# A change to a kernel

A Trainium2 kernel in raw Bass. Each change is traced through the code before it is run; then its result is given, and at the end why.

## The inputs

The reference program's inputs, by name, type and shape:

~~~text
x: float32 [625, 1024]
src: int32 [20000]
dst: int32 [20000]
edge_type_2: int32 [20000]
edge_type_8: int32 [20000]
L0_gnn_ln_weight: float32 [1024]
L0_gnn_W_rel: float32 [2, 1024, 286]
L0_gnn_W_root: float32 [1024, 286]
L0_gnn_conv_bias: float32 [286]
L0_gnn_wo_weight: float32 [286, 1024]
L1_gnn_weight: float32 [8, 1024, 1024]
L1_gnn_root: float32 [1024, 1024]
L1_gnn_bias: float32 [1024]
L1_gnn_w_gate: float32 [2048, 1024]
L1_gnn_b_gate: float32 [1024]
~~~

## The kernel

This version passes the check below. Parts that the changes do not touch are left out, as marked.

~~~python
import math
from contextlib import ExitStack
import concourse.bass as bass
from concourse import mybir
ALU = mybir.AluOpType
ACT = mybir.ActivationFunctionType
AX = mybir.AxisListType
F32 = mybir.dt.float32
BF16 = mybir.dt.bfloat16
F16 = mybir.dt.float16
I32 = mybir.dt.int32
RMAX = bass.bass_isa.ReduceOp.max
P = 128
NODES, D = 625, 1024
NT = -(-NODES // P)
NPAD = NT * P
TAIL = NODES - (NT - 1) * P
EVEN = TAIL // 16 * 16
DC = D // P
HALF = D // 2
F = 286
FC = -(-F // P)
FPAD = FC * P
FREST = F - (FC - 1) * P
R0, R1 = 2, 8
# ... lines 26 to 32 left out
QUAD = 32
# ... lines 34 to 63 left out
U_W0, U_WO, U_ROOT, U_REL = 0, 1, 2, 4
F3 = (1 + R0) * F
FH = F3 // 2
# ... lines 67 to 69 left out
FB = HALF // 2
KB = DC // 2
# ... lines 72 to 81 left out
def build(nc, x_d, src_d, dst_d, t2_d, t8_d, lnw_d, wrel_d, wroot_d, cb_d, wo_d,
          w1_d, root_d, b1_d, wg_d, bg_d, out_d):
    with ExitStack() as ctx:
# ... lines 85 to 88 left out
        def sem(name):
            return ctx.enter_context(nc.semaphore(name))
# ... lines 91 to 93 left out
        xT = sb("xT", [P, 2, DC, NPAD], F16)
# ... lines 95 to 98 left out
        vec = sb("vec", [P, D], F32)
# ... lines 100 to 130 left out
        stats_end = sb("stats_end", [P, 4, 6], F32)
# ... lines 132 to 137 left out
        cz = sb("cz", [P, 2, NT], F32)
        ci = sb("ci", [P, 4], F32)
# ... lines 140 to 205 left out
        zx = [p_mem[:, s * w_p:(s + 1) * w_p].rearrange("p (t f) -> p t f", t=NT) for s in range(2)]
# ... lines 207 to 212 left out
        sc_f, rows_f = sc[:, :, :].bitcast(F32), rows[:, :, :, :].bitcast(F32)
        psP = ps("psP", [P, NT, 512], F32)
# ... lines 215 to 270 left out
        wsum_ready = sem("wsum_ready")
        max_ready = sem("max_ready")
        asum_ready = sem("asum_ready")
# ... lines 274 to 279 stand in the diff
        stot_ready = sem("stot_ready")
        s_hi = sem("s_hi")
        s_lo = sem("s_lo")
# ... lines 283 to 306 left out
        y_factors = sem("y_factors")
        cy_ready = sem("cy_ready")
# ... lines 309 to 313 left out
        wo_added = sem("wo_added")
# ... lines 315 to 321 left out
        root_full = sem("root_full")
        p_hi = sem("p_hi")
        root_done = sem("root_done")
# ... lines 325 to 332 left out
        z_full = sem("z_full")
# ... lines 334 to 337 left out
        diff_ready = sem("diff_ready")
# ... lines 339 to 341 left out
        def unit_weights(i):
            st, hi, lo = flat_weights(i)
            c = FC if i == U_WO else DC
            return [v.rearrange("p (c f) -> p c f", c=c) for v in (st, hi, lo)]
        def flat_weights(i):
# ... lines 347 to 349 left out
            n = FC * D
            return st_mem[:, wo_at:wo_at + n], sp_mem[:, 8192:8192 + n], sp_mem[:, 12288:12288 + n]
        def stage_of(i, slot):
            return root_stage if isinstance(i, int) and i == U_ROOT else stage[:, slot, :]
        def raw_block(i, slot, k, f):
            v = stage_of(i, slot).rearrange("p (c f) -> p c f", c=DC)
            return v[:, k * KB:(k + 1) * KB, f * FB:(f + 1) * FB]
# ... lines 357 to 368 left out
        def scale_col(i, slot):
            return i if i <= U_WO else 2 + slot
# ... lines 371 to 374 left out
            return 2 * -(-P * (t + 1) // (BATCH * PAIR)) + 4
        def agg0_bank(n):
            return psA[:, n, :] if n < 2 else psP[:, 2 + n % 3, :]
# ... lines 378 to 383 stand in the diff
            return 2 * t + h
        REL = U_REL
        def slot_load(i):
            return 16 * ((i + 1) // 2)
# ... lines 388 to 399 left out
        def w0_load(engine, a, n, v):
            part = slice(W0_PARTS[a][0], W0_PARTS[a][1])
            engine.dma_start(unit_weights(U_W0)[0][:, part, n * F:(n + 1) * F],
                             by_chunk(v)[:, part, :]).then_inc(w0_loaded[a], 16)
        def store_end(engine, r0, r1, h):
            r, cols = (NT - 1) * P, slice(h * HALF, (h + 1) * HALF)
            engine.dma_start(out_d[r + r0:r + r1, cols], x[r0:r1, NT - 1, cols]).then_inc(out_stored, 16)
        @block.sync
        def _(sp):
# ... lines 409 to 426 left out
            def turn_x(t):
                for a, ready in ((0, x_hi), (1, x_lo)):
                    sp.wait_ge(ready, t)
                    sp.dma_start_transpose(xT[:, a, :, t * P:(t + 1) * P], x_rows[:, a, :]).then_inc(xT_ready[t], 16)
# ... lines 431 to 434 left out
            sp.dma_start(st_wo[:, 0:FC - 1, :], by_chunk(wo_d[0:(FC - 1) * P, :])).then_inc(stage_full[1], 16)
            for q in range(3):
                sp.dma_start(st_wo[q * QUAD:q * QUAD + FREST, FC - 1, :], wo_d[(FC - 1) * P:F, :]).then_inc(wo_tail_loaded, 16)
# ... lines 438 to 440 left out
            sp.dma_start(stage_of(U_ROOT, 0).rearrange("p (c f) -> p c f", c=DC),
                         by_chunk(root_d[:, 0:HALF])).then_inc(stage_full[0], 16)
            sp.wait_ge(xT_ready[NT - 1], 32)
            sp.dma_start(vec[:, :], b1_d.partition_broadcast(P)).then_inc(bias_loaded, 16)
            sp.wait_ge(wo_lo, FC)
            load(U_ROOT + 1, 1, by_chunk(root_d[:, HALF:D]))
            sp.wait_ge(agg0_full, NT * R0)
# ... lines 448 to 450 left out
            for t in range(NT):
# ... lines 452 to 455 left out
                for a, ready in ((0, x1_hi), (1, x1_lo)):
                    sp.wait_ge(ready, t + 1)
                    sp.dma_start_transpose(xT[:, a, :, t * P:(t + 1) * P], x1_rows[:, t, a, :]).then_inc(x1T_ready[t], 16)
# ... lines 459 to 463 left out
            for h in range(2):
                load(U_GX + h, h, by_chunk(wg_d[D:2 * D, h * HALF:(h + 1) * HALF]))
            sp.wait_ge(p_lo, 5 * 2 * R1)
            sp.dma_start(vec[:, :], bg_d.partition_broadcast(P)).then_inc(gate_bias_loaded, 16)
            load(U_GU, 0, by_chunk(wg_d[0:D, 0:HALF]))
            load(U_GU + 1, 1, by_chunk(wg_d[0:D, HALF:D]))
# ... lines 470 to 489 left out
        def _(pool):
# ... lines 491 to 494 left out
            def unit_max(i, slot, parts=4):
                pool.wait_ge(wsum_ready, 4 * (i - U_ROOT) + 5 if parts == 4 else 1)
                pool.sem_inc(pool_turns, 1)
                nc.gpsimd.partition_all_reduce(ar[:, slot, 0:parts], am[:, slot, 0:parts], P, RMAX).then_inc(max_ready, 1)
            pool.wait_ge(w0_sums, DC // 2 + 2)
            pool.sem_inc(pool_turns, 1)
            nc.gpsimd.partition_all_reduce(ar0[:, :], am0[:, :], P, RMAX).then_inc(max_ready, 1)
# ... lines 502 to 507 stand in the diff
        @block.scalar
        def _(act):
            act.dma_start(lnw[:, :], lnw_d.rearrange("(c p) -> c p", p=P)).then_inc(lnw_loaded, 16)
            for r in range(R0):
# ... lines 512 to 516 left out
            def square_x(t):
# ... lines 518 to 521 left out
                nc.scalar.activation(std[:, 0, t:t + 1], ss[:, t:t + 1], ACT.Sqrt, bias=eps[:, least:least + 1],
                                     scale=1.0 / (D * gain * gain)).then_inc(rms_std_ready, 1)
            def x_high(t):
# ... lines 525 to 529 left out
                nc.scalar.activation(x_rows[:, 0, :], x[:, t, :], ACT.Copy, scale=rstd[:, 0, t:t + 1]).then_inc(x_hi, 1)
            def spread_keys(n, types, bank, gathered):
                act.wait_ge(keys_gathered, gathered)
                nc.scalar.activation(key_spread[:, :, types],
                                     psP[:, bank, 0:NWIN].unsqueeze(2).broadcast_to([P, NWIN, n]),
                                     ACT.Copy).then_inc(keys_spread, 1)
            def split_hi():
                for g in range(2):
                    act.wait_ge(turned, g + 1)
                    nc.scalar.activation(xT[:, 0, 4 * g:4 * g + 4, 0:P],
                                         psA[:, g, :].rearrange("p (c n) -> p c n", c=4),
                                         ACT.Copy, scale=X_GAIN).then_inc(turned_hi, 1)
            def wo_sum():
                act.wait_ge(stage_full[1], slot_load(U_WO))
                nc.scalar.activation(wo_land, flat_weights(U_WO)[0], ACT.Abs, accum_out=am[:, 1, 0:1]).then_inc(wsum_ready, 1)
            def wo_high():
                act.wait_ge(scale_step, 4 * U_WO + 4)
                act.wait_ge(w_used, 1)
                st, hi, _ = unit_weights(U_WO)
                for c in range(FC):
                    nc.scalar.activation(hi[:, c, :], st[:, c, :], ACT.Copy,
                                         scale=sc_f[:, scale_col(U_WO, 1), 2:3]).then_inc(wo_hi, 1)
            def weight_sum(i, slot, loads, parts=range(4)):
                act.wait_ge(stage_full[slot], loads)
                st = stage_of(i, slot)
                for n in parts:
                    part = slice(n * KB * FB, (n + 1) * KB * FB)
                    if isinstance(i, int) and i < U_REL:
                        act.wait_ge(w_used, 1 + slot)
                        land = sp_mem[:, (8 * slot + n) * KB * FB:(8 * slot + n + 1) * KB * FB]
                    else:
                        act.wait_ge(wsum_ready, 4 * (i - U_ROOT) + n + 1)
                        land = p_land
                        if not (isinstance(i, int) and i < U_REL + 2):
                            land = dump[:, :]
                    nc.scalar.activation(land, st[:, part], ACT.Abs,
                                         accum_out=am[:, slot, n:n + 1]).then_inc(wsum_ready, 1)
            def raw_high(i, slot, blocks=range(4)):
                act.wait_ge(scale_step, 4 * i + 4)
                for n in blocks:
                    k, f = RAW[n]
                    b = weight_blocks(i) + n
                    if i >= U_GU:
                        act.wait_ge(prod, STEPS * (SEVEN - 1) + b % RING_W + 1)
                    nc.scalar.activation(split_block(b % RING_W, 0), raw_block(i, slot, k, f), ACT.Copy,
                                         scale=sc_f[:, scale_col(i, slot), 2:3]).then_inc(whi_ready, 1)
            def step_high(j, slot, n, first=False):
                if first:
                    act.wait_ge(root_full, NT if n < 4 else 2 * NT)
# ... lines 579 to 582 left out
                nc.scalar.activation(split_block(n, 0), step_block(REL, slot, n), ACT.Copy,
                                     scale=sc_f[:, scale_col(REL, slot), 2:3]).then_inc(whi_ready, 1)
# ... lines 585 to 596 left out
            def q_high(t, h):
                act.wait_ge(q_full, 2 * t + h + 1)
                src, cols = ((psA[:, 0, F:FH], slice(0, FH - F)), (psA[:, 1, 0:FH], slice(FH - F, F3 - F)))[h]
                nc.scalar.activation(q_part[0][:, t, cols], src, ACT.Copy, scale=PROD_GAIN).then_inc(q_hi, 1)
# ... lines 601 to 608 left out
            def w0_high(*chunks):
                for c in chunks:
                    nc.scalar.activation(hi0[:, c, :], st0[:, c, :], ACT.Copy, scale=w0_scale[:, c:c + 1]).then_inc(w0_hi, 1)
# ... lines 612 to 624 left out
            spread_keys(R0, slice(R1, REL_ALL), 3, 2)
# ... lines 626 to 650 left out
            def elu_exponential(t):
                act.wait_ge(agg0_done, R0 * t + R0)
                nc.scalar.activation(elu_tmp[:, t, :], acc0[:, t, 0:F], ACT.Exp, bias=eps[:, 2:3]).then_inc(elu_exp, 1)
            def y_high(t):
                act.wait_ge(y_turned, t + 1)
# ... lines 656 to 662 stand in the diff
                nc.scalar.activation(acc0[:, t, 0:F], elu_tmp[:, t, :], ACT.Identity, bias=y_shift[:, t:t + 1],
                                     scale=rows_f[:, 0, 2, t:t + 1]).then_inc(y_ready, 1)
            elu_exponential(0)
            elu_exponential(1)
# ... lines 667 to 684 stand in the diff
                                     bias=eps[:, 1:2] if k else eps[:, 3:4]).then_inc(ln_std[k], 1)
            def x1_apply(t):
                act.wait_ge(ln_factors, 2 * t + 2)
                nc.scalar.activation(x[:, t, :], x[:, t, :], ACT.Identity, bias=shift[:, t:t + 1],
                                     scale=rstd[:, 1, t:t + 1]).then_inc(x1_ready, 1)
            def x1_high(t):
                act.wait_ge(y_turned, NT)
                act.wait_ge(x1_ready, t + 1)
                nc.scalar.activation(x1_rows[:, t, 0, :], x[:, t, :], ACT.Copy, scale=X1_GAIN).then_inc(x1_hi, 1)
            for t in range(NT):
                ln_deviation(0, t)
                if t == 0:
                    y_high(NT - 1)
                x1_apply(t)
                x1_high(t)
                if t == 2 or t == 3:
                    weight_sum(U_ROOT + 1, 1, slot_load(U_ROOT + 1), parts=(2 * t - 4, 2 * t - 3))
            raw_high(U_ROOT + 1, 1)
            weight_sum(U_REL, 0, slot_load(U_REL))
# ... lines 704 to 710 left out
            weight_sum(U_REL + 1, 1, slot_load(U_REL + 1))
            act.wait_ge(stot_ready, 4)
            act.wait_ge(root_full, 2 * NT)
            nc.scalar.activation(xT[:, 0, 0:KB, 2 * P:4 * P], s_tot[3], ACT.Copy).then_inc(s_hi, 1)
# ... lines 715 to 717 left out
            def bank(n):
                return psP[:, n, :].rearrange("p (t f) -> p t f", t=2)
            def rel_step(j, slot, loads, settled=True, sums_first=False):
                hi = p_part[slot][0]
                def high(dst, src, gain=1.0):
                    nc.scalar.activation(dst, src, ACT.Copy, scale=gain).then_inc(p_hi, 1)
                act.wait_ge(prod, STEPS * j + 1)
                nc.scalar.activation(p1_tmp, bank(0), ACT.Copy, scale=PROD1_GAIN).then_inc(p1_ready, 1)
# ... lines 726 to 762 left out
            def gate_first(h):
# ... lines 764 to 770 left out
                nc.scalar.activation(zx[h][:, 2:4, 0:FB], bank(0), ACT.Copy,
                                     scale=gate_f[:, h:h + 1]).then_inc(p1_ready, 1)
# ... lines 773 to 779 left out
            def u_high(t):
                nc.scalar.activation(us[:, 0, t, :], u[:, t, :], ACT.Copy, scale=rows_f[:, 1, 2, t:t + 1]).then_inc(us_hi, 1)
# ... lines 782 to 794 left out
            for t in range(NT):
                if t:
                    act.wait_ge(out_factors, 2 * t)
                    nc.scalar.activation(x[:, t - 1, :], x[:, t - 1, :], ACT.Identity, bias=shift[:, t - 1:t],
                                         scale=rstd[:, 2, t - 1:t]).then_inc(out_ready, 1)
# ... lines 800 to 804 left out
        def _(pe):
            pe.wait_ge(ident_ready, P // QUAD)
# ... lines 807 to 846 left out
            def product(out, lhs, i, t, cols, part):
                _, hi, lo = unit_weights(i)
# ... lines 849 to 853 left out
            def packed_product(out, t, cols):
                _, hi, lo = unit_weights(U_WO)
# ... lines 856 to 860 left out
            def raw_product(out, lhs, i, t):
                s0 = weight_blocks(i) % RING_W
                out = out.rearrange("p (k f) -> p k f", k=2)
                for c in range(DC):
                    s, cols = s0 + 2 * (c // KB), slice(c % KB * FB, (c % KB + 1) * FB)
                    for a, b, first in ((0, 0, c == 0), (0, 1, False), (1, 0, False)):
                        last = nc.tensor.matmul(out, lhs[:, a, c, bass.ts(t, P)], wsplit[:, s:s + 2, b, cols],
                                                start=first, stop=(c == DC - 1 and a == 1))
                return last
# ... lines 870 to 915 left out
            gather(psP[:, 4, 0:NWIN], DST64, KEY8).then_inc(keys_gathered, 1)
            gather(psP[:, 3, 0:NWIN], DST64, KEY2).then_inc(keys_gathered, 1)
            pe.wait_ge(wrong_ready, 2)
            nc.tensor.matmul(psP[0:1, 2, 0:RUN + KT], ones[0:EP, :], wrong, start=True, stop=True).then_inc(wrong_counted, 1)
# ... lines 920 to 930 left out
            degrees = psC[:, 0:(R1 + R0) * NT].rearrange("p (r t) -> p r t", t=NT)
# ... lines 932 to 937 left out
            def degrees8(r0, r1):
                for r in range(r0, r1):
                    degree(r, cnt8[:, r, :, :]).then_inc(deg_full, 1)
            pe.wait_ge(q_full, 2 * NT)
            pe.sem_inc(w_used, 1)
            with pe.If(wrong_order >= 1):
                pe.wait_ge(win_copied, BANKS + 4)
# ... lines 945 to 952 stand in the diff
                    for s in range(NT):
                        if n == 0 and s == NT - 1:
                            pe.wait_ge(q_done, 3 * NT + 3)
                        for a in range(2):
                            last = nc.tensor.matmul(agg0_bank(n)[:, 0:F], cnt2[:, r, s, t * P:(t + 1) * P],
                                                    q_part[a][:, s, r * F:(r + 1) * F],
                                                    start=(s == 0 and a == 0), stop=(s == NT - 1 and a == 1))
                    last.then_inc(agg0_full, 1)
            def turn_y(t):
# ... lines 962 to 964 left out
                for c in range(FC - 1):
                    nc.tensor.transpose(psA[:, t % 2, c * P:(c + 1) * P], acc0[:, t, c * P:(c + 1) * P], ident[:, :])
                nc.tensor.transpose(psA[0:3 * QUAD, t % 2, (FC - 1) * P:FPAD],
                                    acc0[:, t, (FC - 1) * P:(FC - 1) * P + 3 * QUAD], ident[:, :]).then_inc(y_turned, 1)
            WO_FREE = {NT: (wo_added, 1), NT + 1: (wo_added, 2), NT + 2: (y_lo, 4), NT + 3: (y_lo, 5), NT + 4: (wo_added, 3)}
            def wo_product(t):
                if t == 0:
                    pe.wait_ge(wo_lo, FC)
                else:
                    pe.wait_ge(agg0_done, NT * R0)
                pe.wait_ge(y_hi, t + 1)
                pe.wait_ge(y_lo, t + 1)
                for h in range(2):
                    n = 2 * t + h
                    if n in WO_FREE:
                        pe.wait_ge(*WO_FREE[n])
                    packed_product(wo_bank(n), t, slice(h * HALF, (h + 1) * HALF)).then_inc(wo_full, 1)
# ... lines 982 to 990 stand in the diff
            pe.wait_ge(lnwT_ready, 1)
            for r in range(R0):
                last = degree(R1 + r, cnt2[:, r, :, :])
# ... lines 994 to 1018 stand in the diff
                second = isinstance(j, int) and j == 1
                gate = isinstance(j, int) and j == 2 * R1 + 1
                def part(n, bank, col, lhs, first, done=False):
                    for tt in range(len(lhs)):
                        for c in range(KB):
                            for a, b in ((0, 0), (0, 1), (1, 0)):
                                last = nc.tensor.matmul(psP[:, bank, (col + tt) * FB:(col + tt + 1) * FB], lhs[tt](a, c),
                                                        split_block(n, b)[:, c, :],
                                                        start=(first and tt == 0 and c == 0 and a == 0 and b == 0),
                                                        stop=False, skip_group_check=True)
                    return last
                def x_tiles(k, *tiles):
                    return [lambda a, c, t=t: xT[:, a, k * KB + c, t * P:(t + 1) * P] for t in tiles]
                def s_tiles(n):
                    return [lambda a, c, t=t: s_mem[:, n, a, c, t * P:(t + 1) * P] for t in range(2)]
                S3, S2, S4 = range(3)
# ... lines 1035 to 1041 stand in the diff
                    pe.wait_ge(p_lo, 5 * (j - 1) + 1)
                blocks_ready(b0 + 1)
                part(B11, Z, 0, x_tiles(0, 0, 1), True)
# ... lines 1045 to 1048 left out
                if first:
                    pe.wait_ge(root_done, 2 * NT)
# ... lines 1051 to 1092 left out
                    last.then_inc(agg_full, 1)
            def rel_products(j):
                seven(j)
# ... lines 1096 to 1102 stand in the diff
            rel_products(2)
            aggregate(1, 0, 1)
            with pe.Fori(0, R1 - 2) as k:
# ... lines 1106 to 1114 left out
            def gate_product(n):
                t, h = GATE[n]
# ... lines 1117 to 1121 left out
                raw_product(psP[:, n % NT, :], uT, U_GU + h, t).then_inc(z_full, 1)
# ... lines 1123 to 1131 left out
            for f in range(2):
                pe.wait_ge(z_done, 1 + gate_turn(NT - 1 + f))
                raw_quarter(psP[:, (2 * NT - 1 + f) % NT, 0:FB], uT, U_GU + 1, NT - 1, f).then_inc(z_full, 1)
        @block.vector
        def _(dve):
            steps = [0]
            def step(ins):
                steps[0] += 1
                ins.then_inc(dve_steps, 1)
                dve.wait_ge(dve_steps, steps[0])
            ts, stt, tt = nc.vector.tensor_scalar, nc.vector.scalar_tensor_tensor, nc.vector.tensor_tensor
# ... lines 1143 to 1164 left out
            for cols, v in ((slice(RUN, RUN + 48), PAD_LOW), (slice(RUN + 48, SPAN), PAD_HIGH)):
                nc.vector.memset(edges_end[:, :, cols], v).then_inc(edges_padded, 1)
# ... lines 1167 to 1192 left out
            tt(starts, below[:, 0:KT, :], below[:, 1:KT + 1, :], ALU.subtract).then_inc(starts_ready, 1)
# ... lines 1194 to 1196 left out
            step(ts(hi_int, src, 4, 8 * (NT + 2), ALU.logical_shift_right, ALU.bitwise_and))
            stt(fields[:, LOW, :], hi_int, -16.0, src, ALU.mult, ALU.add).then_inc(fields_ready, 1)
            ts(fields[:, DST64, :], dst, 64.0, None, ALU.mult).then_inc(fields_ready, 1)
            dve.wait_ge(types_loaded, 96)
            tt(fields[:, KEY8, :], hi_int, edges[:, TYPE8, :], ALU.add).then_inc(fields_ready, 1)
            tt(fields[:, KEY2, :], hi_int, edges[:, TYPE2, :], ALU.add).then_inc(fields_ready, 1)
# ... lines 1203 to 1205 left out
            def order_checks():
                step(ts(tops[:, :], dst[:, STEP:RUN + 1:STEP], 1, None, ALU.bitwise_or))
                tt(wrong[:, 0:RUN], dst[:, 0:RUN], dst[:, 1:RUN + 1], ALU.is_gt).then_inc(wrong_ready, 1)
                tt(wrong[:, RUN:RUN + KT], tops[:, :], dst[:, P - 1:SPAN:STEP], ALU.is_ge).then_inc(wrong_ready, 1)
            def x_low(t):
# ... lines 1211 to 1214 left out
                stt(x_rows[:, 1, :], x[:, t, :], rstd[:, 0, t:t + 1], x_rows[:, 0, :], ALU.mult, ALU.subtract).then_inc(x_lo, 1)
            def split_lo(g):
                dve.wait_ge(turned_hi, g + 1)
                stt(xT[:, 1, 4 * g:4 * g + 4, 0:P], psA[:, g, :].rearrange("p (c n) -> p c n", c=4), X_GAIN,
                    xT[:, 0, 4 * g:4 * g + 4, 0:P], ALU.mult, ALU.subtract).then_inc(turned_split, 1)
            def unit_scale(i, slot, shape_of=None):
                j = shape_of if shape_of is not None else i
                c = scale_col(j, slot)
                dve.wait_ge(max_ready, i + 1)
                if isinstance(i, int) and i <= U_WO:
                    top = ar[:, slot, 0:1]
                else:
                    nc.vector.tensor_reduce(asum[:, slot:slot + 1], ar[:, slot, :], AX.X, ALU.add).then_inc(asum_ready, 1)
                    dve.wait_ge(asum_ready, i - 1)
                    top = asum[:, slot:slot + 1]
                for k, f in enumerate(exponents([sc[:, c, a:a + 1] for a in range(4)], top.bitcast(I32))):
# ... lines 1231 to 1243 stand in the diff
                    b = weight_blocks(i) + n
                    dve.wait_ge(whi_ready, b + 1)
                    stt(split_block(b % RING_W, 1), raw_block(i, slot, k, f), sc_f[:, scale_col(i, slot), 2:3],
                        split_block(b % RING_W, 0), ALU.mult, ALU.subtract).then_inc(wlo_ready, 1)
            def step_low(j, slot, n):
                dve.wait_ge(whi_ready, weight_blocks(U_REL + j) + n + 1)
                stt(split_block(n, 1), step_block(REL, slot, n), sc_f[:, scale_col(REL, slot), 2:3],
                    split_block(n, 0), ALU.mult, ALU.subtract).then_inc(wlo_ready, 1)
            def first_diffs(j, slot):
                if not (isinstance(j, int) and j == 0):
                    dve.wait_ge(wlo_ready, weight_blocks(U_REL + j))
                tt(t_block(0), raw_block(REL, slot, 0, 1), raw_block(REL, slot, 0, 0), ALU.subtract).then_inc(tdiff_ready, 1)
                dve.wait_ge(tdiff_ready, 4 * j + 1)
                tt(t_block(1), raw_block(REL, slot, 1, 1), t_block(0), ALU.subtract).then_inc(tdiff_ready, 1)
            def third_diff(j, slot):
# ... lines 1259 to 1261 left out
                tt(v, v, t_block(1), ALU.subtract).then_inc(tdiff_ready, 1)
            def fourth_diff(j, slot):
                dve.wait_ge(tdiff_ready, 4 * j + 3)
                dve.wait_ge(wlo_ready, weight_blocks(U_REL + j) + T1 + 1)
                tt(t_block(0), raw_block(REL, slot, 1, 1), raw_block(REL, slot, 0, 1), ALU.subtract).then_inc(tdiff_ready, 1)
# ... lines 1267 to 1282 left out
            def onehot_any():
                e = slice(0, RUN)
                nc.vector.tensor_copy(any_f[:, :, 0], fields[:, LOW, e]).then_inc(any_keys, 1)
                tt(any_f[:, :, 1], fields[:, DST64, e], fields[:, KEY8, e], ALU.add).then_inc(any_keys, 1)
                tt(any_f[:, :, 2], fields[:, DST64, e], fields[:, KEY2, e], ALU.add).then_inc(any_keys, 1)
# ... lines 1288 to 1309 left out
            def first_sums(t, h):
                dve.wait_ge(q_hi, 2 * t + (h + 1))
                if h == 0:
                    stt(acc0[:, t, 0:F], psA[:, 0, 0:F], ci[:, 0:1], convb[:, :], ALU.mult, ALU.add).then_inc(q_done, 1)
                src, cols = ((psA[:, 0, F:FH], slice(0, FH - F)), (psA[:, 1, 0:FH], slice(FH - F, F3 - F)))[h]
                stt(q_part[1][:, t, cols], src, PROD_GAIN, q_part[0][:, t, cols], ALU.mult, ALU.subtract).then_inc(q_done, 1)
# ... lines 1316 to 1329 left out
            stt(am0[:, half], am0[:, half], -1.0, am0[:, half], ALU.mult, ALU.max).then_inc(w0_sums, 1)
# ... lines 1331 to 1333 left out
            nc.vector.tensor_reduce(flag[:, :], psP[0:1, 2, 0:RUN + KT], AX.X, ALU.max).then_inc(flag_ready, 1)
# ... lines 1335 to 1339 left out
            ts(w0_scale[:, :], lnwT[:, :], sc_f[:, U_W0, 2:3], None, ALU.mult).then_inc(w0_scaled, 1)
# ... lines 1341 to 1345 left out
            ts(ci[:, 1:2], ci[:, 0:1], 1.0 / PROD_GAIN, None, ALU.mult).then_inc(ci_ready, 1)
            def w0_low(*chunks):
                for c in chunks:
                    dve.wait_ge(w0_hi, c + 1)
                    stt(lo0[:, c, :], st0[:, c, :], w0_scale[:, c:c + 1], hi0[:, c, :], ALU.mult, ALU.subtract).then_inc(w0_lo, 1)
# ... lines 1351 to 1356 left out
            step(ts(convb[:, :], convb[:, :], 1.0, None, ALU.add))
# ... lines 1358 to 1380 left out
            unit_scale(U_WO, 1)
            dve.wait_ge(flag_ready, 1)
            wrong_order = dve.value_load(flag[0:1, 0:1], min_val=0, max_val=EP)
            first_sums(NT - 1, 1)
# ... lines 1385 to 1392 stand in the diff
            step(nc.vector.reciprocal(rc0, rc0))
            step(ts(coef0[:, :, :].rearrange("p r t -> p (r t)"), rc0, ci[:, 1:2], None, ALU.mult))
            dve.wait_ge(acc_padded, 1)
            dve.wait_ge(ci_ready, 1)
            dve.wait_ge(q_done, 3 * NT + 3)
            def agg0_add(t):
                for r in range(R0):
                    n = R0 * t + r
# ... lines 1401 to 1403 left out
                    stt(acc0[:, t, 0:F], agg0_bank(n)[:, 0:F], coef0[:, r, t:t + 1], acc0[:, t, 0:F],
                        ALU.mult, ALU.add).then_inc(agg0_done, 1)
            def elu_end(t):
                dve.wait_ge(elu_exp, t + 1)
                stt(elu_tmp[:, t, :], elu_tmp[:, t, :], 1.0, acc0[:, t, 0:F], ALU.min, ALU.max).then_inc(elu_done, 1)
            def y_factor(t0, t1):
                tiles = slice(t0, t1)
                dve.wait_ge(elu_done, t1)
                step(nc.vector.tensor_reduce(rowmax[:, 0, tiles], elu_tmp[:, tiles, :], AX.X, ALU.max))
                row_scales([rows[:, 0, a, tiles] for a in range(4)], rowmax[:, 0, tiles].bitcast(I32), least=127)
                ts(y_shift[:, tiles], rows_f[:, 0, 2, tiles], -1.0, None, ALU.mult).then_inc(y_factors, 1)
                ts(cy[:, tiles], rows_f[:, 0, 3, tiles], sc_f[:, U_WO, 3:4], 0.5, ALU.mult, ALU.mult).then_inc(cy_ready, 1)
            def y_low(t):
                dve.wait_ge(y_hi, t + 1)
                nodes, third = slice(t * P, (t + 1) * P), slice(2 * QUAD, 3 * QUAD)
                tt(yT[:, 1, 0:FC - 1, nodes], psA[:, t % 2, 0:FPAD - P].rearrange("p (c n) -> p c n", c=FC - 1),
                   yT[:, 0, 0:FC - 1, nodes], ALU.subtract)
                tt(yT[third, 0, FC - 1, nodes], psA[third, t % 2, FPAD - P:FPAD], yT[third, 0, FC - 1, nodes],
                   ALU.subtract).then_inc(y_lo, 1)
            agg0_add(0)
            agg0_add(1)
            elu_end(0)
            elu_end(1)
# ... lines 1427 to 1439 stand in the diff
                nc.vector.bn_aggr(mv[:, k, t, :], stats[:, k, t, :, :].rearrange("p h s -> p (h s)")).then_inc(ln_var[k], 1)
            def norm_reciprocal(k, t):
                dve.wait_ge(ln_std[k], t + 1)
                dve.wait_ge(ln_var[k], t + 1)
                return nc.vector.reciprocal(rstd[:, 1 + k, t:t + 1], std[:, 1 + k, t:t + 1])
            def wo_add(t, h):
# ... lines 1446 to 1452 stand in the diff
                if h:
                    norm_var(0, t)
            def x1_factors(t):
# ... lines 1456 to 1458 left out
            def x1_low(t):
                dve.wait_ge(x1_ready, t + 1)
# ... lines 1461 to 1471 stand in the diff
            wo_add(1, 1)
            x1_factors(1)
            for t in range(2, NT):
                wo_add(t, 0)
                wo_add(t, 1)
                x1_low(t - 1)
                x1_factors(t)
            unit_scale(U_ROOT + 1, 1)
            x1_low(NT - 1)
            raw_low(U_ROOT + 1, 1)
# ... lines 1482 to 1488 stand in the diff
                    dve.wait_ge(root_done, NT)
                step(ts(ci[:, 3:4], sc_f[:, scale_col(REL, h), 3:4], 1.0 / X1_GAIN, None, ALU.mult))
            def x_block(a, k, b):
                return xT[:, a, k * KB:(k + 1) * KB, 2 * b * P:2 * (b + 1) * P]
            A11, A12, A21, A22 = (0, 0), (1, 0), (0, 1), (1, 1)
            def s_sum(n, plus, other, op):
                step(tt(s_tot[n], x_block(0, *plus), x_block(0, *other), op))
                step(tt(s_tot[n], s_tot[n], x_block(1, *plus), ALU.add))
                tt(s_tot[n], s_tot[n], x_block(1, *other), op).then_inc(stot_ready, 1)
            def agg_coef(j, r, slot):
                if not (isinstance(j, int) and j == 0):
                    dve.wait_ge(agg_done, NT * j)
                ts(coef[:, :], rcnt[:, r, :], sc_f[:, scale_col(REL, slot), 3:4], 1.0 / (X1_GAIN * PROD1_GAIN),
                   ALU.mult, ALU.mult).then_inc(coef_ready, 1)
            def agg_add(j, h, *tiles):
                if tiles[0] == 0:
                    dve.wait_ge(coef_ready, j + 1)
                for t in tiles:
                    uv = u[:, t, h * HALF:(h + 1) * HALF]
                    dve.wait_ge(agg_full, NT * j + t + 1)
                    stt(uv, psA[:, (NT * h + t) % 2, :], coef[:, t:t + 1], uv, ALU.mult, ALU.add).then_inc(agg_done, 1)
            def s_low(n, hi, lo):
                dve.wait_ge(s_hi, n + 1)
                tt(lo, s_tot[n], hi, ALU.subtract).then_inc(s_lo, 1)
            def bank(n):
                return psP[:, n, :].rearrange("p (t f) -> p t f", t=2)
            def rel_step(j, slot, agg=None, sums_first=False):
                hi, lo = p_part[slot]
                left, right, low_rows, high_rows = slice(0, FB), slice(FB, HALF), slice(0, 2), slice(2, 4)
                def rest(n, rows, cols, src, gain=1.0):
                    dve.wait_ge(p_hi, 5 * j + n)
                    stt(lo[:, rows, cols], src, gain, hi[:, rows, cols], ALU.mult, ALU.subtract).then_inc(p_lo, 1)
                if agg:
                    agg_coef(agg[0], agg[1], 1 - slot)
                def sum_16():
                    dve.wait_ge(prod, STEPS * j + 2)
                    dve.wait_ge(p1_ready, j + 1)
                    stt(p16_tmp, bank(1), PROD1_GAIN, p1_tmp, ALU.mult, ALU.add).then_inc(p16_ready, 1)
                def sum_22():
                    dve.wait_ge(prod, STEPS * j + 5)
                    stt(p1_tmp, bank(1), PROD1_GAIN, p1_tmp, ALU.mult, ALU.add).then_inc(p167_ready, 1)
                    dve.wait_ge(p167_ready, j + 1)
                    stt(c22[:, :, :], bank(2), PROD1_GAIN, p1_tmp, ALU.mult, ALU.add).then_inc(c22_ready, 1)
# ... lines 1532 to 1555 left out
                stt(p1_tmp, bank(3), PROD1_GAIN, p1_tmp, ALU.mult, ALU.add).then_inc(c21_ready, 1)
# ... lines 1557 to 1563 left out
                stt(p16_tmp, bank(2), PROD1_GAIN, p16_tmp, ALU.mult, ALU.add).then_inc(c12_ready, 1)
# ... lines 1565 to 1590 left out
            tt(s_tot[1], s_tot[1], x_block(1, *A11), ALU.subtract).then_inc(stot_ready, 1)
# ... lines 1592 to 1594 left out
            tt(s_tot[2], s_tot[2], x_block(1, *A12), ALU.add).then_inc(stot_ready, 1)
# ... lines 1596 to 1635 left out
            def gate_16(h):
# ... lines 1637 to 1639 left out
                stt(zx[h][:, 0:2, FB:HALF], bank(1), f, zx[h][:, 2:4, 0:FB], ALU.mult, ALU.add).then_inc(p16_ready, 1)
# ... lines 1641 to 1644 left out
            def gate_22(h):
# ... lines 1646 to 1648 left out
                stt(left, bank(1), f, left, ALU.mult, ALU.add).then_inc(p167_ready, 1)
                dve.wait_ge(p167_ready, j + 1)
                stt(right, bank(2), f, left, ALU.mult, ALU.add).then_inc(c22_ready, 1)
            def gate_21(h):
# ... lines 1653 to 1655 left out
                stt(left, bank(3), f, left, ALU.mult, ALU.add).then_inc(c21_ready, 1)
            def gate_12(h):
# ... lines 1658 to 1666 left out
                stt(right, bank(2), f, right, ALU.mult, ALU.add).then_inc(c12_ready, 1)
                stt(zx[h][:, 4, :], psP[:, 4, :], f, vec[:, h * HALF:(h + 1) * HALF], ALU.mult, ALU.add)
                dve.wait_ge(c12_ready, j + 1)
                tt(right, right, bias_of(h, 1), ALU.add).then_inc(zx_done, 1)
# ... lines 1671 to 1702 left out
            def u_low(t):
                dve.wait_ge(us_hi, t + 1)
                stt(us[:, 1, t, :], u[:, t, :], rows_f[:, 1, 2, t:t + 1], us[:, 0, t, :], ALU.mult, ALU.subtract).then_inc(us_lo, 1)
# ... lines 1706 to 1708 left out
            raw_low(U_GU, 0, (0, 1))
            gate_22(1)
            raw_low(U_GU, 0, (2, 3))
            gate_21(1)
            u_low(2)
            unit_scale(U_GU + 1, 1)
            gate_12(1)
            step(ts(cz[:, 0, :], rows_f[:, 1, 3, :], sc_f[:, scale_col(REL, 0), 3:4], None, ALU.mult))
            def tanh_less_x(t):
                dve.wait_ge(x1_back[t], 16)
                dve.wait_ge(tanh_ready, t + 1)
                tt(u[:, t, :], u[:, t, :], x[:, t, :], ALU.subtract).then_inc(diff_ready, 1)
            raw_low(U_GU + 1, 1)
# ... lines 1722 to 1724 left out
            step(ts(cz[:, 1, :], rows_f[:, 1, 3, :], sc_f[:, scale_col(REL, 1), 3:4], None, ALU.mult))
            def out_row(t):
                norm_reciprocal(1, t).then_inc(out_factors, 1)
                dve.wait_ge(out_factors, 2 * t + 1)
                ts(shift[:, t:t + 1], mv[:, 1, t, 0:1], rstd[:, 2, t:t + 1], -1.0, ALU.mult, ALU.mult).then_inc(out_factors, 1)
            def z_end(t, h, f, bank, full, done=None):
                c = slice(0, HALF) if f is None else slice(f * FB, (f + 1) * FB)
                cols = slice(h * HALF + c.start, h * HALF + c.stop)
                dve.wait_ge(z_full, full)
                z = stt(zx[h][:, t, c], psP[:, bank, 0:c.stop - c.start], cz[:, h, t:t + 1], zx[h][:, t, c], ALU.mult, ALU.add)
                if done:
                    z.then_inc(z_done, 1)
                    dve.wait_ge(z_done, done)
                else:
# ... lines 1739 to 1763 stand in the diff
                xv = x[:, t, h * HALF:(h + 1) * HALF]
                ts(xv, xv, mv[:, 1, t, 0:1], rstd[:, 2, t:t + 1], ALU.subtract, ALU.mult).then_inc(last_ready, 1)
_INS = ["x", "src", "dst", "edge_type_2", "edge_type_8", "L0_gnn_ln_weight", "L0_gnn_W_rel", "L0_gnn_W_root",
# ... lines 1767 to 1782 left out
~~~

## The check

Each version is built for the chip and then run in the instruction-level simulator with its race detector on. The run must end, and the outputs must be finite and agree with the reference within bounds. A version can fail by a data race, a semaphore race, a deadlock, NaN or inf, wrong values, a read of memory that it has not written, or a refusal by the build. The simulator fills memory that was never written with NaN and refuses most reads of bytes that still belong to an earlier tile.

## Change 1, to the kernel above

~~~diff
--- before.py
+++ after.py
@@ -274,6 +274,7 @@
         scale_step = sem("scale_step")
         wo_hi = sem("wo_hi")
         wo_lo = sem("wo_lo")
+        wo_scaled = sem("wo_scaled")
         whi_ready = sem("whi_ready")
         wlo_ready = sem("wlo_ready")
         tdiff_ready = sem("tdiff_ready")
@@ -378,6 +379,8 @@
         def wo_bank(n):
             return (psP[:, n, :] if n < NT else
                     (psP[:, 0, :], psP[:, 1, :], psA[:, 1, :], psA[:, 0, :], psP[:, 2, :])[n - NT])
+        def root_bank(t):
+            return psP[:, (t + 3) % NT, :]
         GATE = [(0, 0), (1, 0), (0, 1), (1, 1)] + [(t, h) for t in range(2, NT) for h in range(2)]
         def gate_turn(n):
             t, h = GATE[n]
@@ -502,6 +505,18 @@
             pool.wait_ge(w0_lo, DC)
             nc.gpsimd.memset(unit_weights(U_WO)[0][:, FC - 1, :], 0.0).then_inc(wo_padded, 1)
             unit_max(U_WO, 1, 1)
+            def wo_low(c):
+                rows_of = slice(QUAD, 2 * QUAD) if c == FC - 1 else slice(0, P)
+                st, hi, lo = (v[rows_of, c, :] for v in unit_weights(U_WO))
+                if c:
+                    pool.wait_ge(wo_lo, c)
+                pool.wait_ge(wo_hi, c + 1)
+                nc.gpsimd.tensor_scalar(st, st, sc_f[rows_of, scale_col(U_WO, 1), 2:3], None, ALU.mult).then_inc(wo_scaled, 1)
+                pool.wait_ge(wo_scaled, c + 1)
+                nc.gpsimd.tensor_tensor(hi if c == FC - 1 else lo, st, hi, ALU.subtract).then_inc(wo_lo, 1)
+            for c in range(FC):
+                wo_low(c)
+            pool.wait_ge(wo_lo, FC)
             with pool.Fori(1, UNITS // 2) as k:
                 for s in range(2):
                     unit_max(2 * k + s, s)
@@ -656,7 +671,7 @@
                 nc.scalar.activation(yT[:, 0, :, t * P:(t + 1) * P],
                                      psA[:, t % 2, 0:FPAD].rearrange("p (c n) -> p c n", c=FC), ACT.Copy).then_inc(y_hi, 1)
             def y_scaled(t):
-                act.wait_ge(y_factors, 1 if t < 2 else 2)
+                act.wait_ge(y_factors, t // 2 + 1)
                 last = elu_tmp[:, t, F - FREST:F].unsqueeze(1).broadcast_to([P, 2, FREST])
                 twice = acc0[:, t, F - FREST + QUAD:F - FREST + 3 * QUAD].rearrange("p (q f) -> p q f", q=2)[:, :, 0:FREST]
                 nc.scalar.activation(twice, last, ACT.Identity, bias=y_shift[:, t:t + 1], scale=rows_f[:, 0, 2, t:t + 1])
@@ -667,18 +682,19 @@
             weight_sum(U_ROOT, 0, slot_load(U_ROOT), parts=(0,))
             y_scaled(0)
             y_scaled(1)
-            weight_sum(U_ROOT, 0, slot_load(U_ROOT), parts=(1, 2, 3))
             elu_exponential(2)
             elu_exponential(3)
             y_high(0)
+            y_high(1)
+            weight_sum(U_ROOT, 0, slot_load(U_ROOT), parts=(1,))
+            y_scaled(2)
             elu_exponential(NT - 1)
-            y_high(1)
-            raw_high(U_ROOT, 0, (0, 1, 2))
-            for t in range(2, NT):
-                y_scaled(t)
+            y_scaled(3)
+            weight_sum(U_ROOT, 0, slot_load(U_ROOT), parts=(2, 3))
+            y_scaled(4)
             y_high(2)
             y_high(3)
-            raw_high(U_ROOT, 0, (3,))
+            raw_high(U_ROOT, 0)
             def ln_deviation(k, t):
                 act.wait_ge(ln_var[k], t + 1)
                 nc.scalar.activation(std[:, 1 + k, t:t + 1], mv[:, k, t, 1:2], ACT.Sqrt,
@@ -945,8 +961,8 @@
                 count_any()
                 pe.wait_ge(any_copied, BANKS + 2)
             pe.wait_ge(q_done, 3 * NT)
-            def aggregate0(t):
-                for r in range(R0):
+            def aggregate0(t, *types):
+                for r in types or range(R0):
                     n = R0 * t + r
                     if n >= 5:
                         pe.wait_ge(agg0_done, n - 2)
@@ -982,9 +998,9 @@
             def root_product(t):
                 if t == 0:
                     blocks_ready(4)
-                pe.wait_ge(wo_added, NT + t + 1 if t < 2 else 2 * NT)
+                pe.wait_ge(wo_added, (NT - 1, NT, NT + 1, NT + 2, 2 * NT)[t])
                 pe.wait_ge(x1T_ready[t], 32)
-                raw_product(psP[:, t, :], xT, U_ROOT, t).then_inc(root_full, 1)
+                raw_product(root_bank(t), xT, U_ROOT, t).then_inc(root_full, 1)
             pe.wait_ge(win_copied, counted(0))
             aggregate0(0)
             pe.wait_ge(win_copied, BANKS + 4)
@@ -994,25 +1010,24 @@
             last.then_inc(deg0_full, 1)
             aggregate0(1)
             aggregate0(2)
-            degrees8(0, 2)
             aggregate0(NT - 2)
-            aggregate0(NT - 1)
+            aggregate0(NT - 1, 0)
             turn_y(0)
             turn_y(1)
-            degrees8(2, 5)
+            aggregate0(NT - 1, 1)
+            degrees8(0, 4)
             wo_product(0)
             turn_y(2)
             turn_y(3)
             wo_product(1)
             turn_y(4)
-            wo_product(2)
-            wo_product(3)
-            degrees8(5, 7)
-            wo_product(4)
+            for t in range(2, NT):
+                wo_product(t)
             pe.wait_ge(wo_full, 2 * NT)
             pe.sem_inc(w_used, 1)
-            degrees8(7, R1)
-            for t in range(NT):
+            root_product(0)
+            degrees8(4, R1)
+            for t in range(1, NT):
                 root_product(t)
             def seven(j):
                 first = isinstance(j, int) and j == 0
@@ -1035,7 +1050,7 @@
                 Z, X, Y, W, V = range(NT)
                 b0 = weight_blocks(U_REL + j)
                 if first:
-                    pe.wait_ge(root_done, NT + 1)
+                    pe.wait_ge(root_done, NT + 3)
                 elif gate:
                     pe.wait_ge(zx_done, 1)
                 else:
@@ -1096,7 +1111,7 @@
             blocks_ready(8)
             for t in range(NT):
                 pe.wait_ge(root_done, t + 1)
-                raw_product(psP[:, t, :], xT, U_ROOT + 1, t).then_inc(root_full, 1)
+                raw_product(root_bank(t), xT, U_ROOT + 1, t).then_inc(root_full, 1)
             seven(0)
             rel_products(1)
             aggregate(0, 0, 0, first=True)
@@ -1231,13 +1246,6 @@
                     if k in (1, 2):
                         dve.wait_ge(scale_step, 4 * i + k)
                     f().then_inc(scale_step, 1)
-            def wo_low(c):
-                st, hi, lo = (v[:, c, :] for v in unit_weights(U_WO))
-                if c == FC - 1:
-                    st, hi, lo = (v[QUAD:2 * QUAD, :] for v in (st, hi, hi))
-                dve.wait_ge(wo_hi, c + 1)
-                scale = sc_f[QUAD:2 * QUAD, scale_col(U_WO, 1), 2:3] if c == FC - 1 else sc_f[:, scale_col(U_WO, 1), 2:3]
-                stt(lo, st, scale, hi, ALU.mult, ALU.subtract).then_inc(wo_lo, 1)
             def raw_low(i, slot, blocks=range(4)):
                 for n in blocks:
                     k, f = RAW[n]
@@ -1385,8 +1393,6 @@
             with dve.If(wrong_order >= 1):
                 dve.wait_ge(win_counted, BANKS + 4)
                 onehot_any()
-            for c in range(FC):
-                wo_low(c)
             dve.wait_ge(deg0_full, 1)
             rc0 = rcnt0[:, :, :].rearrange("p r t -> p (r t)")
             step(ts(rc0, psC[:, R1 * NT:(R1 + R0) * NT], 1.0, None, ALU.max))
@@ -1427,13 +1433,14 @@
             y_factor(0, 2)
             agg0_add(2)
             agg0_add(3)
+            elu_end(2)
+            elu_end(3)
+            y_factor(2, 4)
             agg0_add(4)
-            unit_scale(U_ROOT, 0)
             y_low(0)
-            for t in range(2, NT):
-                elu_end(t)
-            y_factor(2, NT)
             y_low(1)
+            elu_end(4)
+            y_factor(4, NT)
             def norm_stats(k, t, h):
                 step(nc.vector.bn_stats(stats[:, k, t, h, :], x[:, t, h * HALF:(h + 1) * HALF]))
             def norm_var(k, t):
@@ -1446,7 +1453,7 @@
                 n = 2 * t + h
                 dve.wait_ge(wo_full, n + 1)
                 xv = x[:, t, h * HALF:(h + 1) * HALF]
-                dve.wait_ge(cy_ready, min(t // 2, 1) + 1)
+                dve.wait_ge(cy_ready, t // 2 + 1)
                 stt(xv, wo_bank(n), cy[:, t:t + 1], xv, ALU.mult, ALU.add).then_inc(wo_added, 1)
                 dve.wait_ge(wo_added, n + 1)
                 norm_stats(0, t, h)
@@ -1461,11 +1468,13 @@
                 dve.wait_ge(x1_hi, t + 1)
                 stt(x1_rows[:, t, 1, :], x[:, t, :], X1_GAIN, x1_rows[:, t, 0, :], ALU.mult, ALU.subtract).then_inc(x1_lo, 1)
             wo_add(0, 0)
+            unit_scale(U_ROOT, 0)
+            wo_add(0, 1)
             y_low(2)
-            wo_add(0, 1)
             y_low(3)
+            raw_low(U_ROOT, 0, (0, 1, 2))
             x1_factors(0)
-            raw_low(U_ROOT, 0)
+            raw_low(U_ROOT, 0, (3,))
             x1_low(0)
             y_low(4)
             wo_add(1, 0)
@@ -1482,7 +1491,7 @@
             def root_out(h, t):
                 k = NT * h + t + 1
                 dve.wait_ge(root_full, k)
-                stt(u[:, t, h * HALF:(h + 1) * HALF], psP[:, t, :], ci[:, 3:4], vec[:, h * HALF:(h + 1) * HALF],
+                stt(u[:, t, h * HALF:(h + 1) * HALF], root_bank(t), ci[:, 3:4], vec[:, h * HALF:(h + 1) * HALF],
                     ALU.mult, ALU.add).then_inc(root_done, 1)
             def root_factor(h):
                 if h:
@@ -1739,25 +1748,43 @@
                     step(z)
                 step(tt(zx[h][:, t, c], zx[h][:, t, c], u[:, t, cols], ALU.mult))
                 step(stt(x[:, t, cols], x[:, t, cols], 2.0, zx[h][:, t, c], ALU.mult, ALU.add))
-            for t in range(NT):
-                tanh_less_x(t)
+            def z_ahead(t, h):
+                cols = slice(h * HALF, (h + 1) * HALF)
                 dve.wait_ge(diff_ready, t + 1)
-                for h in range(2 if t + 1 < NT else 1):
+                step(tt(zx[h][:, t, :], zx[h][:, t, :], u[:, t, cols], ALU.mult))
+                step(stt(x[:, t, cols], x[:, t, cols], 2.0, zx[h][:, t, :], ALU.mult, ALU.add))
+            def z_last(t, h, f, bank, full):
+                c = slice(f * FB, (f + 1) * FB)
+                cols = slice(h * HALF + c.start, h * HALF + c.stop)
+                dve.wait_ge(z_full, full)
+                step(stt(zx[h][:, t, c], psP[:, bank, 0:FB], cz[:, h, t:t + 1], u[:, t, cols], ALU.mult, ALU.mult))
+                step(tt(x[:, t, cols], x[:, t, cols], zx[h][:, t, c], ALU.add))
+            for t in range(NT - 1):
+                if t + 2 < NT:
+                    tanh_less_x(t)
+                dve.wait_ge(diff_ready, t + 1)
+                for h in range(2):
                     at = GATE.index((t, h))
                     z_end(t, h, None, at % NT, at + 1, 2 * t + h + 1)
-                    if t + 1 < NT:
-                        norm_stats(1, t, h)
-                    else:
-                        for f in range(2):
-                            step(nc.vector.bn_stats(stats_end[:, f, :], x[:, t, f * FB:(f + 1) * FB]))
+                    norm_stats(1, t, h)
                     if t and h == 0:
                         out_row(t - 1)
-                if t + 1 < NT:
-                    norm_var(1, t)
+                    if h == 0 and t + 2 >= NT:
+                        tanh_less_x(t + 1)
+                norm_var(1, t)
+                if t + 3 == NT:
+                    tanh_less_x(t + 1)
             t = NT - 1
+            z_ahead(t, 1)
+            at = GATE.index((t, 0))
+            z_end(t, 0, None, at % NT, at + 1, 2 * t + 1)
             for f in range(2):
-                z_end(t, 1, f, (2 * NT - 1 + f) % NT, 2 * NT + f)
+                step(nc.vector.bn_stats(stats_end[:, f, :], x[:, t, f * FB:(f + 1) * FB]))
+            for f in range(2):
+                z_last(t, 1, f, (2 * NT - 1 + f) % NT, 2 * NT + f)
                 step(nc.vector.bn_stats(stats_end[:, 2 + f, :], x[:, t, HALF + f * FB:HALF + (f + 1) * FB]))
+                if f == 0:
+                    out_row(t - 1)
             nc.vector.bn_aggr(mv[:, 1, t, :], stats_end[:, :, :].rearrange("p h s -> p (h s)")).then_inc(ln_var[1], 1)
             step(norm_reciprocal(1, t))
             for h in range(2):
~~~

### Trace

1. Hunks in order.
 - Semaphore `wo_scaled` is added.
 - `root_bank(t)` = `psP[:, (t + 3) % NT, :]` is added.
 - Pool gains `wo_low`, touching `st`, `hi` and `lo` of U_WO, `wo_scaled` and `wo_lo`.
 - `y_scaled` waits `t // 2 + 1`. The ACT order of `weight_sum`, `elu_exponential`, `y_scaled`, `y_high` and `raw_high` changes.
 - `aggregate0` takes types. `root_product` gets new waits and banks. The PE order of `turn_y`, `degrees8` and `root_product` changes.
 - `seven` waits `root_done` NT+3, and the second root product uses `root_bank`.
 - DVE loses `wo_low`. The order of `elu_end`, `y_factor`, `unit_scale(U_ROOT, 0)` and `raw_low` changes, and so does the `cy_ready` wait. `root_out` reads `root_bank`.
 - The final gate loop is rewritten with `z_ahead` and `z_last`.

2. Pool `wo_low`, FC = 3. At c=0 it waits `wo_hi` 1, scales `st` in place, waits `wo_scaled` 1, subtracts into `lo`, and `wo_lo` becomes 1. At c=1 it waits `wo_lo` 1 and `wo_hi` 2. At c=2 it touches rows 32:64 only and writes `hi` there, as the removed code did.
 Can the in-place write meet ACT's read of the same chunk? `pool.wait_ge(wo_hi, c + 1)` follows that activation's completion. `wo_sum` read all of `st` earlier, and its sum feeds the `scale_step` 8 that `wo_high` awaits. The scalar column `sc_f[.., U_WO, 2:3]` is covered by that same wait.

3. Are the operands legal and the values equal? All are SBUF, which GpSimd reaches, and the scale is a [P,1] column. The removed operation multiplied and subtracted in one instruction. The split form first stores `st * scale` in `st`, whose DMA-loaded weights are read elsewhere as fp32. If the scale is a power of two, as `exponents` suggests, that is exact; otherwise one fp32 rounding is negligible here. Rows 30 and 31 of each tail quadrant come from the `memset` to 0.0, so no NaN enters. Pool-to-Pool order is explicit through `wo_scaled` and `wo_lo`, so the warning that Q7 cores are not ordered by program order does not bite.

4. Who reuses those bytes? `lo` at `sp_mem` 12288 held W0 data. `act.wait_ge(w_used, 1)` precedes `wo_hi`, hence Pool. SP reloads slot 1 after `sp.wait_ge(wo_lo, FC)`, which now follows Pool's last access. `wo_product(0)` waits `wo_lo` 3. PE used to inherit DVE's earlier history through `wo_lo`; it now gets it from `agg0_done`, waited up to 7 in `aggregate0`.

5. Aggregation by type. `types or range(R0)` with `(0,)` gives [0], since a non-empty tuple is true. n=8 uses psP[4] and waits `agg0_done` 6; its previous user n=5 is then drained. n=9 uses psP[2] and waits 7, draining n=6. `turn_y(0)` and `turn_y(1)` now stand between them, on psA[0] and psA[1], whose users n=0 and 1 are drained before `y_ready`.
 Does this block? `y_scaled(0)` and `y_scaled(1)` need `y_factors` 1, which follows only `agg0_add(0)`, `agg0_add(1)` and their ELU. The cycle does not close on printed lines; part of `turn_y` is left out.

6. `y_high(0)` may now write `yT` while n=9 still reads `q_part` and `cnt2`; before, PE order put all aggregates ahead of `y_turned`. Whether `yT` shares bytes with those is in omitted allocations. This stays an unseen risk, not a finding.

7. Factors. `y_factor` calls (0,2), (2,4), (4,5) bring `y_factors` and `cy_ready` to 1, 2, 3. Tiles 0 and 1 wait 1, tiles 2 and 3 wait 2, tile 4 waits 3, on both ACT and DVE. For tile 4, DVE runs `agg0_add(4)`, `y_low(0)`, `y_low(1)`, `elu_end(4)`; ACT issues `y_high(0)`, `y_high(1)`, `y_scaled(2)`, then `elu_exponential(4)`. `y_scaled(2)` needs `y_factors` 2, set before `agg0_add(4)`. All advance.

8. Could `unit_scale(U_ROOT, 0)`, now after `wo_add(0, 0)`, hang? It needs `max_ready` 3, so `wsum_ready` 5, so `weight_sum` parts 2 and 3. ACT issues those before `y_scaled(4)` and `y_high(2)`, and Pool has left `wo_low` by then. `wo_add(0, 0)` needs `wo_full` 1, whose product needs `wo_lo` 3, `y_hi` 1 and `y_lo` 1. DVE then does `y_low(2)` and `y_low(3)`; PE's `turn_y(2)` and `turn_y(3)` precede `wo_product(1)`. `raw_high(U_ROOT, 0)` waits `scale_step` 12, already reachable. `ln_deviation(0, 0)` uses `ln_var` from `wo_add(0, 1)`, then `y_high(4)` waits `turn_y(4)`, which follows `y_low(2)`. No ring forms.

9. Root banks. `root_bank` gives 3, 4, 0, 1, 2. The last `wo_bank` users are n=3 on psP[3], n=4 on psP[4], n=5 on psP[0], n=6 on psP[1], n=9 on psP[2]. The needed `wo_added` values are 4, 5, 6, 7, 10, and the tuple is (4, 5, 6, 7, 10). The second half waits `root_done` t+1, and `root_out` reads the same bank. `seven(0)` starts on Z = psP[0], held by t=2 of the second half, so `root_done` must reach 8; the line says NT+3 = 8. The remaining banks follow `root_done` 10.

10. `degrees8(4, R1)` now follows `root_product(0)`, which needs `wo_added` 4, four low blocks and x1T tile 0. DVE reaches all of these within `wo_add(1, 1)`, and the printed loop after it has no `deg_full` wait. The psC read for `rc0` precedes `agg0_done`, on which PE waits before any `degrees8`. The later consumer is left out.

11. Final loop. `tanh_less_x` runs for 0 and 1 in their own trips, for 2 at trip 2, for 3 after `norm_var(1, 2)`, and for 4 inside trip 3 after h=0. `diff_ready` counts 1..5 in order, before each `z_end`. `z_done` still runs 1..8, then 9 for (4,0), so PE's waits 5 and 6 for the last quarters hold.
 Tile 4's tanh now has to arrive before `norm_var(1, 3)`. The ACT lines producing it are left out; the visible ACT waits do not tie it to that.

12. Arithmetic of the last half. `z_ahead` makes x = 2x + zx·u; `z_last` adds psum·cz·u. The sum equals 2x + (psum·cz + zx)·u, the old result. `z_last` has one PSUM input and each result passes through `step`. `out_row(3)` now comes after quarter f=0; ACT's `out_factors` 8 arrives from it, then deviation 4 follows `ln_var` 5. `norm_reciprocal(1, 4)` comes after that, so nothing waits backwards.

13. Weighing. No printed line yields a fault. The riskiest visible access is Pool's in-place write of U_WO staging, closed by `pool.wait_ge(wo_hi, c + 1)` and, for the reload, `sp.wait_ge(wo_lo, FC)`. Step 6's possible aliasing comes next and rests on unseen lines. The forecast is a pass.

Verdict before the run: it passes the check (chance of passing: 80 in 100).

### Result

The version passed the check. It also gave the right result on a Trainium2 chip.

## Why change 1 passed

A near version failed with a data race:

~~~text
RaceCondition: Serialization hazard (Pool instruction with Q7 core 2 reading SBUF partitions 32-47 then Pool instruction with Q7 core 0 reading SBUF partitions 32-47): the earlier instruction is Pool instruction #16 and engine Pool is only synchronized with Pool instructions through #15 when the current instruction issues; two Q7 cores both reading, or both writing, the same 16 SBUF partitions at the same time can corrupt data and hang the Pool engine (seen on trn2 hardware). Make the Pool engine wait for the earlier instruction's completion before it issues the current one.
Earlier instruction:
[cut]
~~~

From that version to this one:

~~~diff
--- before.py
+++ after.py
@@ -509,4 +509,6 @@
                 rows_of = slice(QUAD, 2 * QUAD) if c == FC - 1 else slice(0, P)
                 st, hi, lo = (v[rows_of, c, :] for v in unit_weights(U_WO))
+                if c:
+                    pool.wait_ge(wo_lo, c)
                 pool.wait_ge(wo_hi, c + 1)
                 nc.gpsimd.tensor_scalar(st, st, sc_f[rows_of, scale_col(U_WO, 1), 2:3], None, ALU.mult).then_inc(wo_scaled, 1)
@@ -515,4 +517,5 @@
             for c in range(FC):
                 wo_low(c)
+            pool.wait_ge(wo_lo, FC)
             with pool.Fori(1, UNITS // 2) as k:
                 for s in range(2):
~~~

The riskiest place is Pool's step to the tail chunk in `wo_low`. For c=0 and c=1 the operands start at partition 0 and span 128, so Q7 core 2 serves partitions 32-47. For c=2, `slice(QUAD, 2 * QUAD)` starts at 32, so core 0 serves 32-47.

`pool.wait_ge(wo_hi, c + 1)` waits for ACT only. The line that orders Pool with itself from one chunk to the next is `if c: pool.wait_ge(wo_lo, c)`: at c=2 it waits for the second subtraction to complete.

The near version lacked it. Its message names core 2, then core 0, both reading 32-47, with Pool synchronized only through #15 when #16 was the earlier instruction. The instructions' names are cut; likely the pair is c=1's `tensor_tensor` and c=2's `tensor_scalar`.

The rule comes from the message: two cores must not both read, or both write, the same 16 partitions at once. The GPSIMD page adds that consecutive Pool instructions are no barrier between cores.

The final `pool.wait_ge(wo_lo, FC)` likely covers the return from start 32 to the full-height `partition_all_reduce`; removing it alone was not run. The removed DVE `wo_low` used the same rows, but no Q7 cores.

The trace in hindsight. The forecast was right. Step 3 decided it: it credits `wo_scaled` and `wo_lo` with ordering Pool against Pool, and Pool's waits on `wo_lo` are what the near version lacked. It never noted that the start shift from 0 to 32 moves core 0 onto core 2's partitions. Step 13 put the in-place write first, closed by `pool.wait_ge(wo_hi, c + 1)`, a line the near version also had.

The bank and wait counts in steps 5, 9 and 11 recount correctly.

Step 4's W0 data at 12288 is a guess; step 8's claim that `turn_y(4)` follows `y_low(2)`, and steps 6, 10 and 11, rest partly on left-out lines. The pass settles step 6's aliasing doubt and step 11's tanh doubt for this check.

To carry over. When work moves to Pool and successive instructions start at different partitions, map each operand's partitions to Q7 cores from its own start, and require a completion wait or an explicit drain wherever two different cores would both read, or both write, the same 16 partitions.
